# GRU driving a coupled FitzHugh-Nagumo layer integrated with fourth-order Runge-Kutta

A Trainium2 kernel in raw Bass, and a series of changes to it. Each change is traced through the code, then its result is given.

The kernel keeps the whole sequence in SBUF and runs `T` step bodies: body 1, a `Fori` from 2 to `T - 2`, then bodies `T - 1` and `T`, the last without GRU work. Each body does four Runge-Kutta stages: ScalarE computes tanh and affine terms, TensorE applies the coupling and the GRU matrices as fp16 high and low parts into five PSUM tensors, VectorE forms the cubic and advances `q`, and Pool updates `h`, the partial sums and `outb`. SP loads inputs and stores one row of `outb` per step. All buffers are single, and every cross-engine order, and most orders within an engine, come from explicit semaphores, whose counts in the step bodies follow the step index `i`.

## The inputs

The reference program's inputs, by name, type and shape:

~~~text
x: float32 [32, 32, 256]
cond_2048: float32 [32, 256]
L0_cond_W_ih: float32 [256, 768]
L0_cond_W_hh: float32 [256, 768]
L0_cond_b_ih: float32 [768]
L0_cond_b_hh: float32 [768]
L1_cond_coupling: float32 [256, 256]
L1_cond_bias: float32 [256]
~~~

## The kernel

This version passes the check below.

~~~python
from contextlib import ExitStack
import concourse.bass as bass
from concourse import mybir
P = 128
B = 32
HALVES = 2
W = HALVES * B
GATES = 3
WSCALE = 256.0
DT = 0.01
HALF = 0.5 * DT
EPS = 0.08
ALPHA = 0.7
BETA = 0.8
CLAMP = 20.0
X = HALF * EPS * BETA
GAM = DT * EPS / 6.0
PE_ = 1 + 2 * (1 - X) + 2 * (1 - X + X * X) + (1 - 2 * X + 2 * X**2 - 2 * X**3)
P_OF_P0 = 1.0 - GAM * PE_ * BETA
P_CONST = GAM * PE_ * ALPHA
P_OF_Q = [GAM * (1 - 2 * X + 2 * X**2 - 2 * X**3), GAM * (2 - 2 * X + 2 * X**2), GAM * (2 - 2 * X), GAM]
STEP = [HALF, HALF, DT, DT / 6.0]
BASE_OF_E = [0.0, -HALF * HALF * EPS, -DT * HALF * EPS * (1 - X), -DT * DT * EPS / 6 * (1 - X + X * X)]
BASE_OF_P0 = [-STEP[s] - BETA * BASE_OF_E[s] for s in range(4)]
BASE_CONST = [ALPHA * BASE_OF_E[s] for s in range(4)]
BASE_OF_Q = [
    [],
    [1 - HALF * HALF * EPS],
    [1 + DT * HALF * EPS * X, -DT * HALF * EPS],
    [-1 / 3 - DT * DT * EPS / 6 * X * X, 1 / 3 + DT * DT * EPS / 6 * X, 2 / 3 - DT * DT * EPS / 6],
]
SELF = [1 + HALF, HALF, DT, 1 / 3 + DT / 6]
def build(nc, x_in, cond_in, wih_in, whh_in, bih_in, bhh_in, coup_in, fbias_in, out):
    f32 = mybir.dt.float32
    f16 = mybir.dt.float16
    ALU = mybir.AluOpType
    ACT = mybir.ActivationFunctionType
    T = x_in.shape[1]
    N3 = wih_in.shape[2]
    ND = coup_in.shape[2]
    ctx = ExitStack()
    with ctx:
        def sb(name, shape, dt=f32):
            return ctx.enter_context(nc.sbuf_tensor(name, shape, dt))
        def pb(name):
            return ctx.enter_context(nc.psum_tensor(name, [P, 512], f32))
        def sem(name):
            return ctx.enter_context(nc.semaphore(name))
        x = sb("x", [P, T * W])
        xb = sb("xb", [P, T * W])
        xhl = sb("xhl", [P, T * 2 * W], f16)
        outb = sb("outb", [P, T * W])
        wih = sb("wih", [P, 2, N3])
        whh = sb("whh", [P, 2, N3])
        coup = sb("coup", [P, 2, ND])
        fbias = sb("fbias", [P, 2])
        brow = sb("brow", [P, N3])
        wih1, wih2 = sb("wih1", [P, 2, N3], f16), sb("wih2", [P, 2, N3], f16)
        whh1, whh2 = sb("whh1", [P, 2, N3], f16), sb("whh2", [P, 2, N3], f16)
        cp1, cp2 = sb("cp1", [P, 2, ND], f16), sb("cp2", [P, 2, ND], f16)
        bsp = sb("bsp", [P, N3], f16)
        pick_both, pick_ih, pick_hh = sb("pick_both", [P, B], f16), sb("pick_ih", [P, B], f16), sb("pick_hh", [P, B], f16)
        h, h1, h2 = sb("h", [P, W]), sb("h1", [P, W], f16), sb("h2", [P, W], f16)
        tr, tz, z, n = sb("tr", [P, W]), sb("tz", [P, W]), sb("z", [P, W]), sb("n", [P, W])
        rh, npre, dhn, zd = sb("rh", [P, W]), sb("npre", [P, W]), sb("dhn", [P, W]), sb("zd", [P, W])
        drive = sb("drive", [P, W])
        qraw = sb("qraw", [P, W])
        q = [sb(f"q{s}", [P, W]) for s in range(4)]
        p0, praw = sb("p0", [P, W]), sb("praw", [P, W])
        t32, t1, t2 = sb("t32", [P, W]), sb("t1", [P, W], f16), sb("t2", [P, W], f16)
        sq, cub, rest = sb("sq", [P, W]), sb("cub", [P, W]), sb("rest", [P, W])
        sdrive = [sb(f"sdrive{s}", [P, W]) for s in range(4)]
        sp0 = [sb(f"sp0_{s}", [P, W]) for s in range(4)]
        base = [[sb(f"base{s}_{r}", [P, W]) for r in range(s + 1)] for s in range(4)]
        base0p = sb("base0p", [P, W])
        pq = [sb(f"pq{r}", [P, W]) for r in range(3)]
        pacc0 = sb("pacc0", [P, W])
        pacc = [sb(f"pacc_{r}", [P, W]) for r in range(3)]
        ps_c, ps_r, ps_z, ps_h, ps_i = pb("ps_c"), pb("ps_r"), pb("ps_z"), pb("ps_h"), pb("ps_i")
        ld_x, ld_wih, ld_whh, ld_coup, ld_b, ld_state, ld_fb = (sem(k) for k in (
            "ld_x", "ld_wih", "ld_whh", "ld_coup", "ld_b", "ld_state", "ld_fb"))
        brow_zero, picks, picks0 = sem("brow_zero"), sem("picks"), sem("picks0")
        hi_x, hi_wih, hi_whh, hi_coup, hi_b, hi_h = (sem(k) for k in ("hi_x", "hi_wih", "hi_whh", "hi_coup", "hi_b", "hi_h"))
        lo_x, lo_wih, lo_whh, lo_coup, lo_b, lo_h = (sem(k) for k in ("lo_x", "lo_wih", "lo_whh", "lo_coup", "lo_b", "lo_h"))
        xb_ready = sem("xb_ready")
        g_rz, g_h, g_r, g_rh, g_np, g_n, g_d, g_z, g_zd, g_hn, g_h1, g_dr = (
            sem("g0_" + k) for k in ("rz", "h", "r", "rh", "np", "n", "d", "z", "zd", "hn", "h1", "dr"))
        rh_ready, h2_ready, qraw_ready, p0_ready, x1_ready, base0p_ready = (
            sem(k) for k in ("rh_ready", "h2_ready", "qraw_ready", "p0_ready", "x1_ready", "base0p_ready"))
        sdrive_ready = sem("sdrive_ready")
        tr_ready, z_ready, tz_ready, zs_ready, m_ready, npre_ready, n_ready, dhn_ready, zd_ready, h_ready = (
            sem(k) for k in ("tr_ready", "z_ready", "tz_ready", "zs_ready", "m_ready", "npre_ready", "n_ready", "dhn_ready",
                             "zd_ready", "h_ready"))
        h1_ready, drive_ready, sdrive0_ready = sem("h1_ready"), sem("drive_ready"), sem("sdrive0_ready")
        q_ready = [sem(f"q_ready{s}") for s in range(4)]
        t1_ready = [sem(f"t1_ready{s}") for s in range(4)]
        t32_ready = [sem(f"t32_ready{s}") for s in range(4)]
        t2_ready = [sem(f"t2_ready{s}") for s in range(4)]
        c_ready = [sem(f"c_ready{s}") for s in range(4)]
        sq_ready = [sem(f"sq_ready{s}") for s in range(4)]
        cub_ready = [sem(f"cub_ready{s}") for s in range(4)]
        rest_ready = [sem(f"rest_ready{s}") for s in range(4)]
        sp0_ready = sem("sp0_ready")
        base_ready = [[sem(f"base_ready{s}_{r}") for r in range(s + 1)] for s in range(4)]
        pq_ready = [sem(f"pq_ready{r}") for r in range(3)]
        pacc_ready = [sem(f"pacc_ready{r}") for r in range(3)]
        praw_ready = sem("praw_ready")
        out_ready, stored = sem("out_ready"), sem("stored")
        def wait(eng, s, value):
            if not isinstance(value, int) or value > 0:
                eng.wait_ge(s, value)
        def at(t, width):
            return bass.ds(t * width, width)
        def loop(eng, body):
            body(1)
            with eng.Fori(2, T - 1) as i:
                body(i)
            body(T - 1, last_gru=True)
            body(T, last=True)
        block = ctx.enter_context(nc.Block())
        @block.sync
        def _(sp):
            for t in (h, qraw, p0):
                sp.dma_start(t[:, :], cond_in).then_inc(ld_state, 16)
            sp.dma_start(wih[:, :, :], wih_in).then_inc(ld_wih, 16)
            sp.dma_start(x[:, :], x_in.rearrange("p t w -> p (t w)")).then_inc(ld_x, 16)
            sp.dma_start(coup[:, :, :], coup_in).then_inc(ld_coup, 16)
            def body(k):
                sp.wait_ge(out_ready, k)
                sp.dma_start(out[bass.ds(k - 1, 1), :, :].rearrange("o p w -> p (o w)"), outb[:, at(k - 1, W)]).then_inc(stored, 16)
            with sp.Fori(1, T + 1) as k:
                body(k)
            sp.wait_ge(stored, 16 * T)
        @block.gpsimd
        def _(pool):
            pool.memset(brow[:, :], 0.0).then_inc(brow_zero, 1)
            pool.memset(pick_both[:, :], 1.0).then_inc(picks, 1)
            pool.memset(pick_ih[:, :], 0.0).then_inc(picks0, 1)
            pool.memset(pick_hh[:, :], 0.0).then_inc(picks0, 1)
            pool.wait_ge(picks0, 2)
            for r in (0, 64):
                pool.memset(pick_ih[r : r + 32, :], 1.0).then_inc(picks, 1)
                pool.memset(pick_hh[r + 32 : r + 64, :], 1.0).then_inc(picks, 1)
            pool.wait_ge(picks, 5)
            pool.wait_ge(ld_x, 16)
            pool.wait_ge(ld_fb, 16)
            xv = x[:, :].rearrange("p (t k b) -> p t k b", k=HALVES, b=B)
            xbv = xb[:, :].rearrange("p (t k b) -> p t k b", k=HALVES, b=B)
            for k in range(HALVES):
                pool.tensor_scalar(xbv[:, :, k, :], xv[:, :, k, :], fbias[:, k : k + 1], None, ALU.add).then_inc(xb_ready, 1)
            pool.wait_ge(g_n, 1)
            pool.tensor_tensor(dhn[:, :], h[:, :], n[:, :], ALU.subtract).then_inc(g_d, 1)
            pool.wait_ge(g_d, 1)
            pool.wait_ge(g_z, 1)
            pool.tensor_tensor(zd[:, :], z[:, :], dhn[:, :], ALU.mult).then_inc(g_zd, 1)
            pool.wait_ge(g_zd, 1)
            pool.tensor_tensor(h[:, :], n[:, :], zd[:, :], ALU.add).then_inc(g_hn, 1)
            pool.wait_ge(g_hn, 1)
            pool.wait_ge(xb_ready, 2)
            pool.tensor_tensor(drive[:, :], xb[:, 0:W], h[:, :], ALU.add).then_inc(g_dr, 1)
            pool.wait_ge(g_h1, 1)
            pool.tensor_tensor(h2[:, :], h[:, :], h1[:, :], ALU.subtract).then_inc(h2_ready, 1)
            def body(i, last_gru=False, last=False):
                first = isinstance(i, int) and i == 1
                pool.wait_ge(sp0_ready, i)
                for s in range(1, 4):
                    pool.tensor_tensor(base[s][0][:, :], sp0[s][:, :], sdrive[s][:, :], ALU.add).then_inc(base_ready[s][0], 1)
                pool.wait_ge(pq_ready[0], i)
                pool.tensor_tensor(outb[:, at(i - 1, W)], x[:, at(i - 1, W)], h[:, :], ALU.add).then_inc(x1_ready, 1)
                if not first:
                    prev = outb[:, at(i - 2, W)]
                    pool.wait_ge(x1_ready, i - 1)
                    pool.tensor_tensor(prev, prev, q[0][:, :], ALU.add).then_inc(out_ready, 1)
                if not last:
                    pool.tensor_tensor(pacc[0][:, :], pacc0[:, :], pq[0][:, :], ALU.add).then_inc(pacc_ready[0], 1)
                    pool.wait_ge(pacc_ready[0], i)
                    pool.wait_ge(pq_ready[1], i)
                    pool.tensor_tensor(pacc[1][:, :], pacc[0][:, :], pq[1][:, :], ALU.add).then_inc(pacc_ready[1], 1)
                    pool.wait_ge(n_ready, i)
                    pool.tensor_tensor(dhn[:, :], h[:, :], n[:, :], ALU.subtract).then_inc(dhn_ready, 1)
                    pool.wait_ge(dhn_ready, i)
                    pool.tensor_tensor(zd[:, :], z[:, :], dhn[:, :], ALU.mult).then_inc(zd_ready, 1)
                    pool.wait_ge(zd_ready, i)
                    pool.tensor_tensor(h[:, :], n[:, :], zd[:, :], ALU.add).then_inc(h_ready, 1)
                    pool.wait_ge(h_ready, i)
                    pool.tensor_tensor(drive[:, :], xb[:, at(i, W)], h[:, :], ALU.add).then_inc(drive_ready, 1)
                    if not last_gru:
                        pool.wait_ge(h1_ready, i)
                        pool.tensor_tensor(h2[:, :], h[:, :], h1[:, :], ALU.subtract).then_inc(h2_ready, 1)
                    pool.wait_ge(pacc_ready[1], i)
                    pool.wait_ge(pq_ready[2], i)
                    pool.tensor_tensor(pacc[2][:, :], pacc[1][:, :], pq[2][:, :], ALU.add).then_inc(pacc_ready[2], 1)
            loop(pool, body)
            pool.wait_ge(q_ready[0], T + 1)
            pool.wait_ge(x1_ready, T)
            pool.tensor_tensor(outb[:, at(T - 1, W)], outb[:, at(T - 1, W)], q[0][:, :], ALU.add).then_inc(out_ready, 1)
        @block.tensor
        def _(pe):
            r_cols, z_cols, n_cols = 0, HALVES, 2 * HALVES
            def mm(ps, half, w, k, tile, mov, start):
                return pe.matmul(ps[:, half * B : (half + 1) * B], w[:, k, tile * P : (tile + 1) * P], mov,
                                 start=start, stop=True, skip_group_check=True)
            def x_part(ps, first_tile, t, pick):
                for half in range(HALVES):
                    tile = first_tile + half
                    pe.matmul(ps[:, half * B : (half + 1) * B], bsp[:, tile * P : (tile + 1) * P], pick[:, :],
                              start=half == 0, stop=True, skip_group_check=True)
                    for k in range(2):
                        xk = [xhl[:, bass.ds(t * 2 * W + part * W + k * B, B)] for part in range(2)]
                        mm(ps, half, wih1, k, tile, xk[0], False)
                        mm(ps, half, wih2, k, tile, xk[0], False)
                        last = mm(ps, half, wih1, k, tile, xk[1], False)
                return last
            def hn_bias():
                for half in range(HALVES):
                    tile = n_cols + half
                    last = pe.matmul(ps_h[:, half * B : (half + 1) * B], bsp[:, tile * P : (tile + 1) * P], pick_hh[:, :],
                                     start=half == 0, stop=True, skip_group_check=True)
                return last
            def h_part(ps, first_tile):
                for half in range(HALVES):
                    tile = first_tile + half
                    for k in range(2):
                        mm(ps, half, whh1, k, tile, h1[:, k * B : (k + 1) * B], False)
                        mm(ps, half, whh2, k, tile, h1[:, k * B : (k + 1) * B], False)
                        last = mm(ps, half, whh1, k, tile, h2[:, k * B : (k + 1) * B], False)
                return last
            pe.wait_ge(picks, 5)
            pe.wait_ge(lo_b, 1)
            pe.wait_ge(lo_x, 1)
            pe.wait_ge(lo_wih, 1)
            x_part(ps_r, r_cols, 0, pick_both)
            x_part(ps_i, n_cols, 0, pick_ih)
            x_part(ps_z, z_cols, 0, pick_both)
            hn_bias()
            pe.wait_ge(lo_whh, 1)
            pe.wait_ge(lo_h, 1)
            h_part(ps_r, r_cols)
            h_part(ps_z, z_cols).then_inc(g_rz, 1)
            h_part(ps_h, n_cols).then_inc(g_h, 1)
            pe.wait_ge(g_z, 1)
            x_part(ps_r, r_cols, 1, pick_both)
            x_part(ps_z, z_cols, 1, pick_both)
            pe.wait_ge(g_np, 1)
            x_part(ps_i, n_cols, 1, pick_ih)
            hn_bias()
            pe.wait_ge(h2_ready, 1)
            h_part(ps_r, r_cols)
            h_part(ps_h, n_cols).then_inc(rh_ready, 1)
            def coupling_hi():
                for half in range(HALVES):
                    for k in range(2):
                        tk = t1[:, k * B : (k + 1) * B]
                        mm(ps_c, half, cp1, k, half, tk, half == 0 and k == 0)
                        mm(ps_c, half, cp2, k, half, tk, False)
            def coupling_lo():
                for half in range(HALVES):
                    for k in range(2):
                        last = mm(ps_c, half, cp1, k, half, t2[:, k * B : (k + 1) * B], False)
                return last
            pe.wait_ge(lo_coup, 1)
            def body(i, last_gru=False, last=False):
                for s in range(4):
                    pe.wait_ge(t1_ready[s], i)
                    coupling_hi()
                    pe.wait_ge(t2_ready[s], i)
                    coupling_lo().then_inc(c_ready[s], 1)
                    if last:
                        continue
                    if s == 0:
                        h_part(ps_z, z_cols).then_inc(z_ready, 1)
                        if not last_gru:
                            pe.wait_ge(tr_ready, i)
                            x_part(ps_r, r_cols, i + 1, pick_both)
                    if s == 2 and not last_gru:
                        pe.wait_ge(npre_ready, i)
                        pe.wait_ge(tz_ready, i)
                        x_part(ps_i, n_cols, i + 1, pick_ih)
                        x_part(ps_z, z_cols, i + 1, pick_both)
                        hn_bias()
                    if s == 3 and not last_gru:
                        pe.wait_ge(h2_ready, i + 1)
                        h_part(ps_r, r_cols)
                        h_part(ps_h, n_cols).then_inc(rh_ready, 1)
            loop(pe, body)
        @block.scalar
        def _(act):
            act.dma_start(whh[:, :, :], whh_in).then_inc(ld_whh, 16)
            act.dma_start(fbias[:, :], fbias_in).then_inc(ld_fb, 16)
            act.wait_ge(brow_zero, 1)
            for r in (0, 64):
                act.dma_start(brow[r : r + 1, :], bih_in).then_inc(ld_b, 16)
                act.dma_start(brow[r + 32 : r + 33, :], bhh_in).then_inc(ld_b, 16)
            def affine(out_, in_, scale, shift=0.0):
                return act.activation(out_, in_, ACT.Copy, scale=scale, bias=shift)
            act.wait_ge(ld_state, 48)
            affine(h1[:, :], h[:, :], 1.0).then_inc(hi_h, 1)
            act.wait_ge(ld_b, 64)
            affine(bsp[:, :], brow[:, :], WSCALE).then_inc(hi_b, 1)
            act.wait_ge(ld_wih, 16)
            affine(wih1[:, :, :], wih[:, :, :], WSCALE).then_inc(hi_wih, 1)
            act.wait_ge(ld_x, 16)
            xv = x[:, :].rearrange("p (t w) -> p t w", w=W)
            xhlv = xhl[:, :].rearrange("p (t a w) -> p t a w", a=2, w=W)
            affine(xhlv[:, :, 0, :], xv, 1.0).then_inc(hi_x, 1)
            act.wait_ge(ld_whh, 16)
            affine(whh1[:, :, :], whh[:, :, :], WSCALE).then_inc(hi_whh, 1)
            act.wait_ge(ld_coup, 16)
            affine(cp1[:, :, :], coup[:, :, :], WSCALE).then_inc(hi_coup, 1)
            act.wait_ge(g_rz, 1)
            act.activation(tr[:, :], ps_r[:, 0:W], ACT.Tanh, scale=0.5 / WSCALE).then_inc(g_r, 1)
            act.activation(tz[:, :], ps_z[:, 0:W], ACT.Tanh, scale=0.5 / WSCALE).then_inc(g_r, 1)
            act.wait_ge(g_r, 2)
            affine(z[:, :], tz[:, :], 0.5, 0.5).then_inc(g_z, 1)
            act.wait_ge(g_np, 1)
            act.activation(n[:, :], npre[:, :], ACT.Tanh, scale=1.0 / WSCALE).then_inc(g_n, 1)
            act.wait_ge(g_hn, 1)
            affine(h1[:, :], h[:, :], 1.0).then_inc(g_h1, 1)
            act.wait_ge(g_dr, 1)
            for s in range(4):
                affine(sdrive[s][:, :], drive[:, :], STEP[s], BASE_CONST[s]).then_inc(sdrive_ready, 1)
            def body(i, last_gru=False, last=False):
                for s in range(4):
                    qs = qraw if s == 0 else q[s]
                    act.wait_ge(qraw_ready if s == 0 else q_ready[s], i)
                    act.activation(t1[:, :], qs[:, :], ACT.Tanh).then_inc(t1_ready[s], 1)
                    act.activation(t32[:, :], qs[:, :], ACT.Tanh).then_inc(t32_ready[s], 1)
                    if s == 0:
                        act.wait_ge(p0_ready, i)
                        for r in range(1, 4):
                            ins = affine(sp0[r][:, :], p0[:, :], BASE_OF_P0[r])
                        ins.then_inc(sp0_ready, 1)
                        if not last:
                            affine(pacc0[:, :], p0[:, :], P_OF_P0, P_CONST)
                        act.wait_ge(q_ready[0], i)
                        affine(pq[0][:, :], q[0][:, :], P_OF_Q[0]).then_inc(pq_ready[0], 1)
                        if not last:
                            act.wait_ge(rh_ready, i)
                            act.activation(tr[:, :], ps_r[:, 0:W], ACT.Tanh, scale=0.5 / WSCALE).then_inc(tr_ready, 1)
                    if last:
                        continue
                    if s == 1:
                        affine(pq[1][:, :], q[1][:, :], P_OF_Q[1]).then_inc(pq_ready[1], 1)
                        act.wait_ge(z_ready, i)
                        act.activation(tz[:, :], ps_z[:, 0:W], ACT.Tanh, scale=0.5 / WSCALE).then_inc(tz_ready, 1)
                        act.wait_ge(tz_ready, i)
                        affine(z[:, :], tz[:, :], 0.5, 0.5).then_inc(zs_ready, 1)
                        act.wait_ge(npre_ready, i)
                        act.activation(n[:, :], npre[:, :], ACT.Tanh, scale=1.0 / WSCALE).then_inc(n_ready, 1)
                    if s == 2:
                        affine(pq[2][:, :], q[2][:, :], P_OF_Q[2]).then_inc(pq_ready[2], 1)
                        if not last_gru:
                            act.wait_ge(h_ready, i)
                            affine(h1[:, :], h[:, :], 1.0).then_inc(h1_ready, 1)
                    if s == 3:
                        act.wait_ge(drive_ready, i)
                        affine(sdrive[0][:, :], drive[:, :], STEP[0], BASE_CONST[0]).then_inc(sdrive0_ready, 1)
                        for r in range(1, 4):
                            affine(sdrive[r][:, :], drive[:, :], STEP[r], BASE_CONST[r])
            loop(act, body)
        @block.vector
        def _(dve):
            def stt(out_, in0, scalar, in1, op0=ALU.mult, op1=ALU.add):
                return dve.scalar_tensor_tensor(out_, in0, scalar, in1, op0, op1)
            def clip(out_, in_):
                return dve.tensor_scalar(out_, in_, CLAMP, -CLAMP, ALU.min, ALU.max)
            def base_of_p0():
                return stt(base0p[:, :], p0[:, :], BASE_OF_P0[0], sdrive[0][:, :])
            dve.wait_ge(hi_h, 1)
            dve.tensor_tensor(h2[:, :], h[:, :], h1[:, :], ALU.subtract).then_inc(lo_h, 1)
            dve.wait_ge(hi_b, 1)
            stt(bsp[64:128, :], brow[64:128, :], WSCALE, bsp[64:128, :], op1=ALU.subtract).then_inc(lo_b, 1)
            dve.wait_ge(hi_wih, 1)
            stt(wih2[:, :, :], wih[:, :, :], WSCALE, wih1[:, :, :], op1=ALU.subtract).then_inc(lo_wih, 1)
            dve.wait_ge(hi_x, 1)
            xv = x[:, :].rearrange("p (t w) -> p t w", w=W)
            xhlv = xhl[:, :].rearrange("p (t a w) -> p t a w", a=2, w=W)
            dve.tensor_tensor(xhlv[:, :, 1, :], xv, xhlv[:, :, 0, :], ALU.subtract).then_inc(lo_x, 1)
            dve.wait_ge(hi_whh, 1)
            stt(whh2[:, :, :], whh[:, :, :], WSCALE, whh1[:, :, :], op1=ALU.subtract).then_inc(lo_whh, 1)
            dve.wait_ge(hi_coup, 1)
            stt(cp2[:, :, :], coup[:, :, :], WSCALE, cp1[:, :, :], op1=ALU.subtract).then_inc(lo_coup, 1)
            dve.wait_ge(g_h, 1)
            dve.wait_ge(g_r, 2)
            stt(rh[:, :], tr[:, :], 1.0, ps_h[:, 0:W], ALU.add, ALU.mult).then_inc(g_rh, 1)
            dve.wait_ge(g_rh, 1)
            stt(npre[:, :], rh[:, :], 0.5, ps_i[:, 0:W]).then_inc(g_np, 1)
            dve.wait_ge(ld_state, 48)
            dve.tensor_copy(q[0][:, :], qraw[:, :]).then_inc(qraw_ready, 1)
            dve.tensor_copy(praw[:, :], p0[:, :]).then_inc(p0_ready, 1)
            dve.wait_ge(sdrive_ready, 4)
            base_of_p0().then_inc(base0p_ready, 1)
            def base_term(s, r, i):
                dve.wait_ge(base_ready[s][r], i)
                return stt(base[s][r + 1][:, :], q[r][:, :], BASE_OF_Q[s][r], base[s][r][:, :]).then_inc(base_ready[s][r + 1], 1)
            def tanh_rest(s, i):
                dve.wait_ge(t32_ready[s], i)
                dve.tensor_tensor(t2[:, :], t32[:, :], t1[:, :], ALU.subtract).then_inc(t2_ready[s], 1)
            def advance(s, i, dst, ready):
                dve.wait_ge(rest_ready[s], i)
                dve.wait_ge(c_ready[s], i)
                stt(dst[:, :], ps_c[:, 0:W], STEP[s] / WSCALE, rest[:, :]).then_inc(ready, 1)
            def body(i, last_gru=False, last=False):
                first = isinstance(i, int) and i == 1
                dve.wait_ge(qraw_ready, i)
                if first:
                    dve.tensor_copy(q[0][:, :], qraw[:, :]).then_inc(q_ready[0], 1)
                else:
                    clip(q[0][:, :], qraw[:, :]).then_inc(q_ready[0], 1)
                dve.tensor_tensor(sq[:, :], qraw[:, :], qraw[:, :], ALU.mult).then_inc(sq_ready[0], 1)
                dve.wait_ge(q_ready[0], i)
                dve.wait_ge(base0p_ready, i)
                stt(base[0][0][:, :], q[0][:, :], SELF[0], base0p[:, :]).then_inc(base_ready[0][0], 1)
                dve.wait_ge(sq_ready[0], i)
                if first:
                    dve.tensor_tensor(cub[:, :], sq[:, :], q[0][:, :], ALU.mult).then_inc(cub_ready[0], 1)
                else:
                    stt(cub[:, :], sq[:, :], CLAMP * CLAMP, q[0][:, :], ALU.min, ALU.mult).then_inc(cub_ready[0], 1)
                tanh_rest(0, i)
                dve.wait_ge(cub_ready[0], i)
                dve.wait_ge(base_ready[0][0], i)
                stt(rest[:, :], cub[:, :], -STEP[0] / 3, base[0][0][:, :]).then_inc(rest_ready[0], 1)
                base_term(1, 0, i)
                advance(0, i, q[1], q_ready[1])
                for s in range(1, 4):
                    if s == 2:
                        base_term(3, 0, i)
                    if s == 3:
                        base_term(3, 2, i)
                    dve.wait_ge(q_ready[s], i)
                    stt(sq[:, :], q[s][:, :], STEP[s] / 3, q[s][:, :], ALU.mult, ALU.mult).then_inc(sq_ready[s], 1)
                    if s == 1 and not last:
                        dve.wait_ge(tr_ready, i)
                        stt(rh[:, :], tr[:, :], 1.0, ps_h[:, 0:W], ALU.add, ALU.mult).then_inc(m_ready, 1)
                    if s == 2:
                        base_term(2, 1, i)
                    if s == 3 and not last:
                        dve.wait_ge(pacc_ready[2], i)
                        stt(praw[:, :], q[3][:, :], P_OF_Q[3], pacc[2][:, :]).then_inc(praw_ready, 1)
                    dve.wait_ge(sq_ready[s], i)
                    stt(cub[:, :], sq[:, :], SELF[s], q[s][:, :], ALU.subtract, ALU.mult).then_inc(cub_ready[s], 1)
                    tanh_rest(s, i)
                    dve.wait_ge(cub_ready[s], i)
                    dve.wait_ge(base_ready[s][s], i)
                    dve.tensor_tensor(rest[:, :], base[s][s][:, :], cub[:, :], ALU.subtract).then_inc(rest_ready[s], 1)
                    if s == 1:
                        if not last:
                            dve.wait_ge(m_ready, i)
                            stt(npre[:, :], rh[:, :], 0.5, ps_i[:, 0:W]).then_inc(npre_ready, 1)
                        base_term(2, 0, i)
                    if s == 2:
                        base_term(3, 1, i)
                    if s == 3 and not last:
                        dve.wait_ge(praw_ready, i)
                        clip(p0[:, :], praw[:, :]).then_inc(p0_ready, 1)
                    if s < 3:
                        advance(s, i, q[s + 1], q_ready[s + 1])
                    else:
                        advance(s, i, qraw, qraw_ready)
                if not last:
                    dve.wait_ge(p0_ready, i + 1)
                    dve.wait_ge(sdrive0_ready, i)
                    base_of_p0().then_inc(base0p_ready, 1)
            loop(dve, body)
            dve.wait_ge(qraw_ready, T + 1)
            dve.wait_ge(out_ready, T - 1)
            clip(q[0][:, :], qraw[:, :]).then_inc(q_ready[0], 1)
def kernel(x, cond_2048, L0_cond_W_ih, L0_cond_W_hh, L0_cond_b_ih, L0_cond_b_hh, L1_cond_coupling, L1_cond_bias):
    import concourse.bacc as bacc
    import numpy as np
    from concourse.bass_utils import run_bass_kernel_spmd
    def features_first(a):
        a = np.asarray(a)
        return np.ascontiguousarray(np.moveaxis(a.reshape(HALVES, P, *a.shape[1:]), 0, 1))
    x, cond = np.asarray(x), np.asarray(cond_2048)
    nb, T, D = x.shape
    xt = features_first(x.transpose(2, 1, 0))
    arrays = {
        "x": np.ascontiguousarray(xt.transpose(0, 2, 1, 3)).reshape(P, T, W),
        "cond": features_first(cond.T).reshape(P, W),
        "wih": features_first(L0_cond_W_ih),
        "whh": features_first(L0_cond_W_hh),
        "bih": np.asarray(L0_cond_b_ih).reshape(1, -1),
        "bhh": np.asarray(L0_cond_b_hh).reshape(1, -1),
        "coup": features_first(np.asarray(L1_cond_coupling).T),
        "fbias": features_first(L1_cond_bias).reshape(P, HALVES),
    }
    nc = bacc.Bacc("TRN2", target_bir_lowering=False, num_devices=1)
    args = [nc.dram_tensor(k + "_dram", a.shape, mybir.dt.from_np(a.dtype), kind="ExternalInput").ap() for k, a in arrays.items()]
    out = nc.dram_tensor("out_dram", (T, P, W), mybir.dt.from_np(np.dtype("float32")), kind="ExternalOutput").ap()
    build(nc, *args, out)
    got = run_bass_kernel_spmd(nc, [{k + "_dram": a for k, a in arrays.items()}], core_ids=[0]).results[0]["out_dram"]
    return np.ascontiguousarray(np.asarray(got).reshape(T, P, HALVES, nb).transpose(3, 0, 2, 1)).reshape(nb, T, D)
~~~

## The check

Each version is built for the chip and then run in the instruction-level simulator with its race detector on. The run must end, and the outputs must be finite and agree with the reference within bounds. A version can fail by a data race (a PSUM bank conflict among them), a semaphore race, a deadlock, NaN or inf, wrong values, a read of memory that it has not written, or a refusal by the build. The simulator fills memory that was never written with NaN and refuses most reads of bytes that still belong to an earlier tile.

## Change 1, to the kernel above

~~~diff
--- before.py
+++ after.py
@@ -340,6 +340,7 @@
                     if last:
                         continue
                     if s == 1:
+                        act.wait_ge(q_ready[1], i)
                         affine(pq[1][:, :], q[1][:, :], P_OF_Q[1]).then_inc(pq_ready[1], 1)
                         act.wait_ge(z_ready, i)
                         act.activation(tz[:, :], ps_z[:, 0:W], ACT.Tanh, scale=0.5 / WSCALE).then_inc(tz_ready, 1)
@@ -348,7 +349,9 @@
                         act.wait_ge(npre_ready, i)
                         act.activation(n[:, :], npre[:, :], ACT.Tanh, scale=1.0 / WSCALE).then_inc(n_ready, 1)
                     if s == 2:
+                        act.wait_ge(q_ready[2], i)
                         affine(pq[2][:, :], q[2][:, :], P_OF_Q[2]).then_inc(pq_ready[2], 1)
+                    if s == 3:
                         if not last_gru:
                             act.wait_ge(h_ready, i)
                             affine(h1[:, :], h[:, :], 1.0).then_inc(h1_ready, 1)
~~~

The change adds ScalarE waits on `q_ready[1]` and `q_ready[2]` before the `pq` writes, and moves the `h1` refresh from stage `s == 2` to stage `s == 3`. Two things are to be checked: whether the waits on `q_ready[3]`, `h1_ready` and `pacc_ready[2]` form no cycle across ScalarE, Pool and VectorE, and whether every `h_part` read of the old `h1` finishes before `h1` is rewritten.

Each later ScalarE stage already opens with `act.wait_ge(qraw_ready if s == 0 else q_ready[s], i)`, so the two added waits ask for counts already reached. The moved refresh follows the stage 3 tanh pair and so needs `q_ready[3]`. VectorE raises that in its stage 2 `advance`, ahead of its stage 3 `dve.wait_ge(pacc_ready[2], i)`. Pool reaches `h_ready` from `pq_ready[1]` and `n_ready`, both raised in ScalarE's stage 1. The order is `q_ready[3]`, `h1_ready`, Pool's `h2`, `pacc[2]`, `pacc_ready[2]`, then `praw`. It never returns to `q_ready[3]`, so there is no cycle.

The old `h1` is read by `h_part` for `ps_r` and `ps_h`, ending in `rh_ready`, and for `ps_z` in stage 0, ending in `z_ready`. ScalarE waits for both at `i`, in stages 0 and 1. The Trainium skill's TensorE page says matmuls complete in program order, so these increments cover every earlier matmul. Pool's own read of the old `h1` raised `h2_ready` to `i`, which TensorE awaited before `rh_ready` reached `i`. Every read precedes the rewrite.

Verdict: it passes the check.

Result: the version passed the check.

## Change 2, to the kernel above

~~~diff
--- before.py
+++ after.py
@@ -463,7 +463,6 @@
                     base_of_p0().then_inc(base0p_ready, 1)
             loop(dve, body)
             dve.wait_ge(qraw_ready, T + 1)
-            dve.wait_ge(out_ready, T - 1)
             clip(q[0][:, :], qraw[:, :]).then_inc(q_ready[0], 1)
 def kernel(x, cond_2048, L0_cond_W_ih, L0_cond_W_hh, L0_cond_b_ih, L0_cond_b_hh, L1_cond_coupling, L1_cond_bias):
     import concourse.bacc as bacc
~~~

The change removes VectorE's wait for `out_ready` to reach `T - 1` before the closing `clip` into `q[0]`. Two things are to be checked: whether ScalarE's read of `q[0]` into `pq[0]` in the last body is complete before that `clip` writes, and whether Pool's read of `q[0]` for `prev` in the last body is complete before it as well.

In body `T`, ScalarE issues `affine(pq[0][:, :], q[0][:, :], P_OF_Q[0])` in stage 0, and after it the stage 1 tanh that raises `t32_ready[1]` to `T`. ScalarE's queue is strict FIFO, and VectorE waits for that count in `tanh_rest`, ahead of the closing `clip`. ScalarE's read is ordered.

Pool's read is `pool.tensor_tensor(prev, prev, q[0][:, :], ALU.add).then_inc(out_ready, 1)`, which lifts `out_ready` to `T - 1`. In earlier bodies VectorE's wait for `pacc_ready[2]` covered it, because that add stands behind the read in Pool's queue. The add is under `if not last:`, so in body `T` the Pool counts VectorE awaits are `base_ready[1][0]`, `base_ready[2][0]` and `base_ready[3][0]`, all raised by instructions in front of the read.

The remaining wait, `dve.wait_ge(qraw_ready, T + 1)`, counts VectorE's own first copy and `T` advances. The last advance needs `c_ready[3]`, which TensorE raises after `t1_ready[3]` and `t2_ready[3]`, from ScalarE and VectorE. The `clip` can therefore overwrite `q[0]` while Pool is still adding it into row `T - 2`: a data race.

Verdict: it fails with a data race.

Result: the version failed with a data race.

~~~text
RaceCondition: Single-core race (core 0)
WRITE(q0) without proper synchronization with prior op READ(q0) which is Pool instruction #426, but this WRITE is only synchronized with Pool instructions through #424.
Prior Instruction I-217 :  PL TensorTensor wait:S[x1_ready]>=31 out=[dt.float32@outb_set+1920:[[2048, 128], [1, 64]]] in=[dt.float32@outb_set+1920:[[2048, 128], [1, 64]], dt.float32@q0_set:[[64, 128], [1, 64]]] op=AluOpType.add  update:S[out_ready]++1
[cut]
~~~

## Change 3, to the kernel above

~~~diff
--- before.py
+++ after.py
@@ -63,7 +63,7 @@
         h, h1, h2 = sb("h", [P, W]), sb("h1", [P, W], f16), sb("h2", [P, W], f16)
         tr, tz, z, n = sb("tr", [P, W]), sb("tz", [P, W]), sb("z", [P, W]), sb("n", [P, W])
         rh, npre, dhn, zd = sb("rh", [P, W]), sb("npre", [P, W]), sb("dhn", [P, W]), sb("zd", [P, W])
-        drive = sb("drive", [P, W])
+        drive, x1 = sb("drive", [P, W]), sb("x1", [P, W])
         qraw = sb("qraw", [P, W])
         q = [sb(f"q{s}", [P, W]) for s in range(4)]
         p0, praw = sb("p0", [P, W]), sb("praw", [P, W])
@@ -160,17 +160,17 @@
             pool.tensor_tensor(drive[:, :], xb[:, 0:W], h[:, :], ALU.add).then_inc(g_dr, 1)
             pool.wait_ge(g_h1, 1)
             pool.tensor_tensor(h2[:, :], h[:, :], h1[:, :], ALU.subtract).then_inc(h2_ready, 1)
+            pool.tensor_tensor(x1[:, :], x[:, 0:W], h[:, :], ALU.add).then_inc(x1_ready, 1)
             def body(i, last_gru=False, last=False):
                 first = isinstance(i, int) and i == 1
                 pool.wait_ge(sp0_ready, i)
                 for s in range(1, 4):
                     pool.tensor_tensor(base[s][0][:, :], sp0[s][:, :], sdrive[s][:, :], ALU.add).then_inc(base_ready[s][0], 1)
                 pool.wait_ge(pq_ready[0], i)
-                pool.tensor_tensor(outb[:, at(i - 1, W)], x[:, at(i - 1, W)], h[:, :], ALU.add).then_inc(x1_ready, 1)
                 if not first:
-                    prev = outb[:, at(i - 2, W)]
                     pool.wait_ge(x1_ready, i - 1)
-                    pool.tensor_tensor(prev, prev, q[0][:, :], ALU.add).then_inc(out_ready, 1)
+                    pool.tensor_tensor(outb[:, at(i - 2, W)], x1[:, :], q[0][:, :], ALU.add).then_inc(out_ready, 1)
+                    pool.tensor_tensor(x1[:, :], x[:, at(i - 1, W)], h[:, :], ALU.add).then_inc(x1_ready, 1)
                 if not last:
                     pool.tensor_tensor(pacc[0][:, :], pacc0[:, :], pq[0][:, :], ALU.add).then_inc(pacc_ready[0], 1)
                     pool.wait_ge(pacc_ready[0], i)
@@ -193,7 +193,7 @@
             loop(pool, body)
             pool.wait_ge(q_ready[0], T + 1)
             pool.wait_ge(x1_ready, T)
-            pool.tensor_tensor(outb[:, at(T - 1, W)], outb[:, at(T - 1, W)], q[0][:, :], ALU.add).then_inc(out_ready, 1)
+            pool.tensor_tensor(outb[:, at(T - 1, W)], x1[:, :], q[0][:, :], ALU.add).then_inc(out_ready, 1)
         @block.tensor
         def _(pe):
             r_cols, z_cols, n_cols = 0, HALVES, 2 * HALVES
@@ -463,7 +463,6 @@
                     base_of_p0().then_inc(base0p_ready, 1)
             loop(dve, body)
             dve.wait_ge(qraw_ready, T + 1)
-            dve.wait_ge(out_ready, T - 1)
             clip(q[0][:, :], qraw[:, :]).then_inc(q_ready[0], 1)
 def kernel(x, cond_2048, L0_cond_W_ih, L0_cond_W_hh, L0_cond_b_ih, L0_cond_b_hh, L1_cond_coupling, L1_cond_bias):
     import concourse.bacc as bacc
~~~

The change keeps the sum of `x` and `h` in a new buffer `x1`, first filled before the loop, and drops VectorE's closing wait on `out_ready`. Two things are to be checked: whether each `x1` is read into `outb` before it is overwritten, with `x1_ready` counts matching, and whether Pool's last in-loop read of `q[0]` is ordered before the closing `clip`.

The fill before the loop raises `x1_ready` to 1. Body 1 skips `if not first:`. Each body from 2 waits for `i - 1`, reads `x1` into `outb`, rewrites it and raises the count to `i`, reaching the `T` of the closing wait. The counts match, so each read sees a finished `x1`.

In body 2, the read that raises `out_ready` and the rewrite `pool.tensor_tensor(x1[:, :], x[:, at(i - 1, W)], h[:, :], ALU.add)` are adjacent Pool instructions. No wait stands between them, so the rewrite issues without the read's completion being known: a write-after-read race on `x1` under the check. On a chip this pair does no harm: the Trainium skill's GPSIMD page has each core finish its share before starting the next, and both instructions span 128 partitions.

The second place is a fault too. In body `T` the last Pool counts VectorE awaits are `base_ready[1][0]` to `base_ready[3][0]`, raised before the read of `q[0]`, so the closing `clip` is unordered. It comes after all `T` bodies; the `x1` overwrite is met first, in body 2.

Verdict: it fails with a data race.

Result: the version failed with a data race.

~~~text
RaceCondition: Single-core race (core 0)
WRITE(x1) without proper synchronization with prior op READ(x1) which is Pool instruction #36, but this WRITE is only synchronized with Pool instructions through #32.
Prior Instruction I-144 :  PL TensorTensor out=[dt.float32@outb_set:R[Pool_tmp_151][[2048, 128], [1, 64]]] in=[dt.float32@x1_set:[[64, 128], [1, 64]], dt.float32@q0_set:[[64, 128], [1, 64]]] op=AluOpType.add  update:S[out_ready]++1
Current Instruction I-153 :  PL TensorTensor out=[dt.float32@x1_set:[[64, 128], [1, 64]]] in=[dt.float32@x_set:R[Pool_tmp_158][[2048, 128], [1, 64]], dt.float32@h_set:[[64, 128], [1, 64]]] op=AluOpType.add  update:S[x1_ready]++1
~~~
